# A change to a kernel

A Trainium2 kernel in raw Bass. Each change is traced through the code before it is run; then its result is given, and at the end why.

## The inputs

From the reference program:

~~~python
kernel_name = 'mk_adaln_d1_jaxref_r8_7d505d'
~~~

The reference program's inputs, by name, type and shape:

~~~text
L0_attn_X: float32 [16, 512, 128]
L0_attn_W_in: float32 [772, 128]
L0_attn_conv_w: float32 [512, 4]
L0_attn_conv_b: float32 [512]
L0_attn_dt_bias: float32 [4]
L0_attn_A_log: float32 [4]
L0_attn_D: float32 [4]
L0_attn_norm_w: float32 [256]
L0_attn_W_out: float32 [128, 256]
L0_ffn_Wg: float32 [8, 128]
L0_ffn_W1: float32 [8, 256, 128]
L0_ffn_b1: float32 [8, 256]
L0_ffn_W2: float32 [8, 256, 128]
L0_ffn_b2: float32 [8, 256]
L0_ffn_W3: float32 [8, 128, 256]
L0_ffn_b3: float32 [8, 128]
L0_c: float32 [16, 128]
L0_wmod: float32 [128, 768]
~~~

## The kernel

This version passes the check below. Parts that the changes do not touch are left out, as marked.

~~~python
import math
from contextlib import ExitStack
import concourse.bass as bass
from concourse import mybir
ALU = mybir.AluOpType
ACT = mybir.ActivationFunctionType
AX = mybir.AxisListType
F32 = mybir.dt.float32
F32R = mybir.dt.float32r
BF16 = mybir.dt.bfloat16
U32 = mybir.dt.uint32
I32 = mybir.dt.int32
P = 128
# ... lines 14 to 18 left out
NH = 4
HD = DI // NH
NCT = 4
KC = 4
# ... lines 23 to 27 left out
J = 2 * C
CS = C * 2 * NH
# ... lines 30 to 46 left out
TABLE = (("ident", P), ("upto", P), ("after", P), ("before", P), ("expo", J), ("experts", E), ("conv_w", NCT * KC),
         ("conv_b", NCT), ("norm_w", 2), ("dt_bias", CS), ("a_log", CS), ("d_row", NH), ("ct", B), ("wg", E),
         ("wdt", NH), ("steps", KT), ("lower", (E + 1) * E), ("tile_no", NTILES), ("region", E), ("token", J),
         ("pad", 2), ("turn", LAST), ("dump_from", LAST), ("dump_token", 4), ("b3_expert", 1), ("b3_rest", 2))
NTABLE = sum(n for _, n in TABLE)
def program(nc, d):
    ctx = ExitStack()
    with ctx:
# ... lines 55 to 74 left out
        ident, upto, after, before = part["ident"], part["upto"], part["after"], part["before"]
# ... lines 76 to 102 left out
        da = sb("da", [P, CS])
        mda = sb("mda", [P, C, 2 * NH, P])
        decay = sb("decay", [P, C, 2, NH, P])
# ... lines 106 to 178 left out
        wout = mda[:, 0, 0:2, :]
        wmod = mda[:, 1, 0:6, :]
# ... lines 181 to 194 left out
        dt_psum, dt_taken, neg_abs_ready, exp_neg_ready, da_ready = (sem("dt_psum"), sem("dt_taken"), sem("neg_abs_ready"),
                                                                     sem("exp_neg_ready"), sem("da_ready"))
        in_psum, tap0, tapped, silued = sem("in_psum"), sem("tap0"), sem("tapped"), sem("silued")
        z_psum, z_ready = sem("z_psum"), sem("z_ready")
        mda_ready, seg_psum, decayed, fade_ready = sem("mda_ready"), sem("seg_psum"), sem("decayed"), sem("fade_ready")
# ... lines 200 to 224 left out
        def wait(eng, s, v):
            if v > 0:
                eng.wait_ge(s, v)
        def wide(ap, n):
            return ap.unsqueeze(2).to_broadcast([P, ap.shape[1], n])
        def is_pair(p):
            return 0 <= p < NP
# ... lines 232 to 240 left out
        def _(sp_):
# ... lines 242 to 295 left out
            sp_.dma_start(d["out"][NTOK:NTOK + 3 * TR, :].rearrange("(c p) m -> p c m", p=P),
                          zero[:, :].unsqueeze(1).to_broadcast([P, 6, D])).then_inc(dump_set, 16)
            sp_.dma_start(d["rows"][DUMP:DUMP + 2 * TR, :].rearrange("(c p) m -> p c m", p=P), dump_rows).then_inc(dump_set, 16)
            sp_.wait_ge(gates_out, 16)
            for i in range(-3, 12):
                if is_pair(i):
                    load_gates(i)
                if is_tile(PT * i - 21):
                    load_rows(PT * i - 21)
                if is_tile(PT * i - 20):
                    load_rows(PT * i - 20)
                if is_tile(PT * i - 22):
                    load_weights(PT * i - 22)
                if is_tile(PT * i - 21):
                    load_weights(PT * i - 21)
                if is_tile(PT * i - 19):
                    load_rows(PT * i - 19)
                if is_tile(PT * i - 20):
                    load_weights(PT * i - 20)
                if is_tile(PT * i - 19):
                    load_weights(PT * i - 19)
                if is_tile(PT * i - 18):
                    load_rows(PT * i - 18)
                if is_tile(PT * i - 17):
                    load_rows(PT * i - 17)
                if is_tile(PT * i - 18):
                    load_weights(PT * i - 18)
                if is_pair(i):
                    store_x1(i)
                if is_tile(PT * i - 16):
                    load_rows(PT * i - 16)
                if is_tile(PT * i - 17):
                    load_weights(PT * i - 17)
                if is_pair(i + 3):
                    reload_x(i + 3)
                if is_tile(PT * i - 16):
                    load_weights(PT * i - 16)
                if is_tile(PT * i - 15):
                    load_rows(PT * i - 15)
                if is_tile(PT * i - 14):
                    load_rows(PT * i - 14)
                if is_tile(PT * i - 15):
                    load_weights(PT * i - 15)
            sp_.wait_ge(x1_stored, 16 * NP)
            sp_.wait_ge(dump_set, 32)
            landed(sp_, NTILES - 2)
            landed(sp_, NTILES - 1)
        @block.gpsimd
        def _(pool):
            pool.dma_start(win[:, :], d["win"]).then_inc(win_in, 16)
            nc.gpsimd.memset(pad[:, :, 0:PAY - 1], 0.0)
            nc.gpsimd.memset(dump_rows[:, :, 0:PAY - 1], 0.0)
            nc.gpsimd.memset(zero[:, :], 0.0).then_inc(zero_ready, 1)
            pool.wait_ge(const_ready, 1)
            def power(dst, src):
                return nc.gpsimd.tensor_tensor(out=dst[:, :], in0=src[:, :], in1=expo[:, :], op=ALU.pow)
            def power_norm1(p):
                pool.wait_ge(norm1_var, p + 1)
                wait(pool, xn_ready, p)
                power(rstd1, var1).then_inc(norm1_rstd, 1)
            def power_norm2(p):
                pool.wait_ge(norm2_var, p + 1)
                wait(pool, xn2_ready, p)
                power(rstd2, var2).then_inc(norm2_rstd, 1)
            def power_y(p):
                pool.wait_ge(ms_ready, p + 1)
                wait(pool, x1_ready, p)
                power(rstdy, ms).then_inc(rstdy_ready, 1)
            def weight_by_dt(p, c):
                wait(pool, tok_ready, C * p + c + 1)
                wait(pool, da_ready, p + 1)
                wait(pool, ya_psum, C * p + c - 1)
                nc.gpsimd.tensor_tensor(out=xdt[:, c % 2, :, :].rearrange("p k (h d) -> p k h d", h=NH),
                                        in0=tok[:, c, :, 0:DI].rearrange("p k (h d) -> p k h d", h=NH),
                                        in1=dt[:, c * J:(c + 1) * J].rearrange("p (k h) -> p k h", k=2).unsqueeze(3).to_broadcast([P, 2, NH, HD]),
                                        op=ALU.mult).then_inc(xdt_ready, 1)
            def weight_by_decay(p, c):
                wait(pool, xdt_ready, C * p + c + 1)
                wait(pool, fade_ready, p + 1)
                wait(pool, sn_psum, (C - 1) * p + (0, -1, 1)[c])
                nc.gpsimd.tensor_tensor(out=xdecay[:, c % 2, :, :].rearrange("p k (h d) -> p (k h) d", h=NH),
# ... lines 377 to 387 stand in the diff
                if q >= C:
                    pool.wait_ge(second_ready, p + 1)
                k, j = divmod(2 * q, J)
                for n in (j, j + 1):
                    pool.indirect_dma_start(d["rows"], bass.IndirectOffsetOnAxis(ap=pos[:, k, n:n + 1], axis=0),
                                            payload[:, n, :], None).then_inc(scattered, 16)
            def second_weight(p):
                pool.wait_ge(scattered, 16 * 2 * J * p + 16 * J)
                nc.gpsimd.tensor_copy(payload[:, :, 2 * D], wtop[:, 1, :]).then_inc(second_ready, 1)
            turn_reg = pool.alloc_register("turn_even"), pool.alloc_register("turn_odd")
            def add_out(t):
                if t == 0:
                    pool.wait_ge(dump_set, 32)
                landed(pool, t - 2)
                if t <= NTILES - LAST:
                    landed(pool, t - 1)
                else:
                    pool.wait_ge(turns_ready, 1)
                    n = t - NTILES + LAST
                    if n == 1:
                        pool.reg_add(turn_reg[1], pool.value_load(turn_of[0:1, 1:2], min_val=0, max_val=32 * NTILES), 32)
                    if n < LAST - 1:
                        after_it = pool.value_load(turn_of[0:1, n + 1:n + 2], min_val=0, max_val=32 * NTILES)
                    else:
                        after_it = 0
                    pool.wait_ge(added[(t + 1) % 2], turn_reg[n % 2])
                    pool.reg_add(turn_reg[(n + 1) % 2], after_it, 32)
                pool.wait_ge(x1_stored, 16 * (pair_of_tile(t) + 1))
                pool.wait_ge(xs_in[t % XSR], 16 * (t // XSR + 1))
                pool.wait_ge(ro_ready, t + 1)
                for c in range(2):
                    pool.indirect_dma_start(d["out"], bass.IndirectOffsetOnAxis(ap=xs[:, t % XSR, c, PAY - 1:PAY].bitcast(U32), axis=0),
                                            xs[:, t % XSR, c, 0:D], None, compute_op=ALU.add).then_inc(added[t % 2], 16)
            for i in range(-2, 13):
                if is_pair(i):
                    weight_by_dt(i, 1)
                    weight_by_decay(i, 1)
                if is_tile(PT * i - 27):
                    add_out(PT * i - 27)
                if is_pair(i - 2):
                    scatter(i - 2, 7)
                if is_tile(PT * i - 26):
                    add_out(PT * i - 26)
                if is_pair(i):
                    weight_by_dt(i, 2)
                if is_pair(i + 2):
                    power_norm1(i + 2)
                if is_pair(i):
                    weight_by_decay(i, 2)
                if is_tile(PT * i - 25):
                    add_out(PT * i - 25)
                if is_pair(i):
# ... lines 440 to 448 stand in the diff
                if is_tile(PT * i - 23):
                    add_out(PT * i - 23)
# ... lines 451 to 462 stand in the diff
                if is_tile(PT * i - 21):
                    add_out(PT * i - 21)
                if is_pair(i):
                    power_y(i)
                if is_pair(i - 1):
                    scatter(i - 1, 5)
                if is_tile(PT * i - 20):
                    add_out(PT * i - 20)
                if is_pair(i + 1):
                    weight_by_dt(i + 1, 0)
                if is_pair(i):
                    power_norm2(i)
                if is_pair(i - 1):
                    scatter(i - 1, 6)
                if is_pair(i + 1):
                    weight_by_decay(i + 1, 0)
        @block.scalar
        def _(act):
            act.wait_ge(consts_in, 16 * 3)
            nc.scalar.activation(exp_a[:, :], a_log, ACT.Exp).then_inc(s_act, 1)
            nc.scalar.activation(cs[:, :], ct[:, :], ACT.Silu).then_inc(s_cs, 1)
            def modulations():
                act.wait_ge(s_mod, 1)
                for r in (SA, SB):
                    nc.scalar.activation(mod[:, r, :], FG[:, r * B:(r + 1) * B], ACT.Copy)
                for r in (CA, CB):
                    last = nc.scalar.activation(mod[:, r, :], FG[:, r * B:(r + 1) * B], ACT.Copy, bias=1.0)
                last.then_inc(s_modt, 1)
                act.wait_ge(s_modt, 1)
            def normalise(dst, src, rstd, shift):
                for j in range(J):
                    last = nc.scalar.activation(dst[:, j, :], src[:, j, :], ACT.Identity, bias=shift[:, j:j + 1],
                                                scale=rstd[:, j:j + 1])
                return last
            def modulate(dst, r_shift, r_scale, p):
                for k in range(2):
                    b = 2 * p + k
                    last = nc.scalar.activation(dst[:, k * L:(k + 1) * L], T[:, k, :], ACT.Identity,
                                                bias=mod[:, r_shift, b:b + 1], scale=mod[:, r_scale, b:b + 1])
                return last
            def normalise1(p):
                act.wait_ge(norm1_shift, p + 1)
                wait(act, xt_all, p)
                normalise(xn, x[:, p % XR, :, :], rstd1, shift1).then_inc(xn_ready, 1)
            def normalise2(p):
                act.wait_ge(norm2_shift, p + 1)
                wait(act, h2_psum, p)
                normalise(xn2, x[:, p % XR, :, :], rstd2, shift2).then_inc(xn2_ready, 1)
            def modulate1(p):
                act.wait_ge(xt_all, p + 1)
                wait(act, in_psum, 2 * NCT * p)
                wait(act, z_psum, 4 * p)
                wait(act, dt_psum, p)
                modulate(h, SA, CA, p).then_inc(h_ready, 1)
            def modulate2(p):
                act.wait_ge(h2_psum, p + 1)
                wait(act, h2tok_psum, p)
                wait(act, logit_psum, p)
                modulate(h2, SB, CB, p).then_inc(h2_ready, 1)
            def take_tokens(p, c):
                act.wait_ge(tok_psum, C * p + c + 1)
                wait(act, xdt_ready, C * (p - 1) + c + 1)
                wait(act, xskip_ready, C * (p - 1) + c + 1)
                wait(act, sn_psum, (C - 1) * (p - 1) + min(c + 1, C - 1))
                nc.scalar.activation(tok[:, c, :, :], T[:, :, 0:DI + P], ACT.Copy).then_inc(tok_ready, 1)
            def weight_by_d(p, c):
                act.wait_ge(tok_ready, C * p + c + 1)
                wait(act, y_ready, C * p + c - 1)
                for hh in range(NH):
                    e = slice(hh * HD, (hh + 1) * HD)
                    last = nc.scalar.activation(xskip[:, c % 2, :, e], tok[:, c, :, e], ACT.Copy, scale=d_row[:, hh:hh + 1])
                last.then_inc(xskip_ready, 1)
            def squares(p, c):
                act.wait_ge(y_ready, C * p + c + 1)
                wait(act, sq_ready, C * p + c)
                wait(act, ms_ready, p)
                for k in range(2):
                    last = nc.scalar.activation(square[:, k, :], y[:, c % 2, k, :], ACT.Square,
                                                accum_out=ss[:, k * C + c:k * C + c + 1])
                last.then_inc(sq_ready, 1)
            def take_yt(p, c):
                act.wait_ge(yt_psum, C * p + c + 1)
                wait(act, out_psum, p)
                nc.scalar.activation(yt[:, c, :, :].rearrange("p k e -> p (k e)"), S[:, :], ACT.Copy).then_inc(yt_ready, 1)
            def conv_first(f, n):
                t, k = n // 2, n % 2
                act.wait_ge(in_psum, 2 * NCT * f + n + 1)
                if t <= 2:
                    wait(act, tok_psum, C * f)
                if t >= 2:
                    wait(act, g_psum, f)
                if t == 3:
                    wait(act, yb_psum, (C - 1) * f)
                nc.scalar.activation(xbc[:, t, k, :], T[:, k, :], ACT.Identity, bias=conv_b[:, t:t + 1],
                                     scale=conv_w[:, t * KC + KC - 1:t * KC + KC]).then_inc(tap0, 1)
            def conv_silu(f, t):
                act.wait_ge(tapped, 2 * NCT * f + 2 * t + 2)
                nc.scalar.activation(xbc[:, t, :, :], xbc[:, t, :, :], ACT.Silu).then_inc(silued, 1)
            def z_silu(f, m):
                act.wait_ge(z_psum, 4 * f + m + 1)
                if f == 0 and m == 0:
                    act.wait_ge(gates_out, 16)
                wait(act, y_ready, C * (f - 1) + 2 + 2 * (m % 2))
                nc.scalar.activation(zs[:, 2 * m:2 * m + 2, :].rearrange("p c e -> p (c e)"), (YA, YB)[m % 2][:, :],
                                     ACT.Silu).then_inc(z_ready, 1)
            def edge_exp(f):
                act.wait_ge(edge_psum, f + 1)
                wait(act, yb_taken, (C - 1) * f)
                wait(act, state_ready, (C - 1) * f)
                nc.scalar.activation(edge[:, :, :].rearrange("p k n -> p (k n)"), S[:, 0:2 * CS], ACT.Exp).then_inc(edge_ready, 1)
            def decay_exp(f, m):
                act.wait_ge(seg_psum, J * f + m + 1)
# ... lines 575 to 580 stand in the diff
                nc.scalar.activation(exp_neg[:, :], neg_abs[:, :], ACT.Exp).then_inc(exp_neg_ready, 1)
            def second_tanh(p):
                act.wait_ge(gap_ready, p + 1)
                wait(act, pos_ready, p)
                nc.scalar.activation(tanh[:, :], gap[:, :], ACT.Tanh, scale=0.5).then_inc(tanh_ready, 1)
            def expert_silu(t):
                act.wait_ge(ug_psum, t + 1)
                act.wait_ge(wt_in[t % WR], 16 * (t // WR + 1))
                wait(act, hid_ready, t - 1)
                for f in range(FT):
                    last = nc.scalar.activation(sg[:, t % 2, f * TR:(f + 1) * TR], FG[:, f * TR:(f + 1) * TR], ACT.Silu,
                                                bias=wt[:, t % WR, B12 + f:B12 + f + 1])
                last.then_inc(sg_ready, 1)
            def expert_input(t):
                act.wait_ge(xt_psum, t + 1)
                wait(act, uv_psum, t - 1)
                nc.scalar.activation(xt[:, t % 2, :], FX[:, 0:TR], ACT.Copy).then_inc(xt_ready, 1)
            def load_payload(p):
                act.wait_ge(h2tok_psum, p + 1)
                wait(act, scattered, 16 * 2 * J * p)
                nc.scalar.activation(payload[:, :, 0:D], T[:, :, :].rearrange("p k (c m) -> p (k c) m", c=C),
                                     ACT.Copy).then_inc(h2tok_ready, 1)
                act.wait_ge(gate_b_in[p % 2], 16 * (p // 2 + 1))
                for k in range(2):
                    last = nc.scalar.activation(payload[:, k * C:(k + 1) * C, D:2 * D],
                                                gate_b[:, p % 2, k, :].unsqueeze(1).to_broadcast([P, C, D]), ACT.Copy)
                last.then_inc(payload_ready, 1)
            normalise1(0)
            modulations()
            for i in range(-2, 13):
                if is_tile(PT * i - 24):
                    expert_input(PT * i - 24)
                if is_pair(i - 1):
                    modulate2(i - 1)
                if is_tile(PT * i - 25):
                    expert_silu(PT * i - 25)
                if is_pair(i + 1):
                    conv_first(i + 1, 0)
                    conv_first(i + 1, 1)
                if is_pair(i):
                    weight_by_d(i, 1)
                if is_tile(PT * i - 24):
                    expert_silu(PT * i - 24)
                if is_pair(i + 1):
                    softplus_exp(i + 1)
                if is_pair(i):
                    squares(i, 0)
                    take_yt(i, 0)
                if is_tile(PT * i - 23):
                    expert_input(PT * i - 23)
                if is_pair(i - 1):
                    second_tanh(i - 1)
                    load_payload(i - 1)
                if is_pair(i):
                    weight_by_d(i, 2)
                if is_pair(i + 1):
                    conv_first(i + 1, 2)
                if is_tile(PT * i - 22):
                    expert_input(PT * i - 22)
                if is_tile(PT * i - 23):
                    expert_silu(PT * i - 23)
                if is_tile(PT * i - 21):
                    expert_input(PT * i - 21)
                if is_tile(PT * i - 22):
                    expert_silu(PT * i - 22)
                if is_pair(i + 1):
                    conv_silu(i + 1, 0)
                    conv_first(i + 1, 3)
                if is_tile(PT * i - 20):
                    expert_input(PT * i - 20)
                if 0 < i + 2 < NP:
                    normalise1(i + 2)
                if is_tile(PT * i - 21):
                    expert_silu(PT * i - 21)
                if is_pair(i):
                    take_yt(i, 1)
                if is_pair(i + 1):
                    conv_first(i + 1, 4)
                    conv_silu(i + 1, 1)
                    conv_first(i + 1, 5)
                if is_pair(i):
# ... lines 662 to 667 stand in the diff
                    expert_silu(PT * i - 20)
                if is_tile(PT * i - 19):
                    expert_input(PT * i - 19)
                if is_pair(i):
                    squares(i, 2)
                    take_yt(i, 2)
# ... lines 674 to 688 stand in the diff
                    z_silu(i + 1, 3)
                    conv_silu(i + 1, 3)
                if is_pair(i + 2):
                    modulate1(i + 2)
                if is_pair(i + 1):
                    decay_exp(i + 1, 0)
                    decay_exp(i + 1, 1)
                    decay_exp(i + 1, 2)
                if is_tile(PT * i - 18):
                    expert_input(PT * i - 18)
                if is_pair(i + 1):
                    decay_exp(i + 1, 3)
                    edge_exp(i + 1)
                    decay_exp(i + 1, 4)
                    take_tokens(i + 1, 0)
                    decay_exp(i + 1, 5)
                    decay_exp(i + 1, 6)
                if is_tile(PT * i - 17):
                    expert_input(PT * i - 17)
                if is_pair(i + 1):
                    weight_by_d(i + 1, 0)
                    decay_exp(i + 1, 7)
                if is_tile(PT * i - 18):
                    expert_silu(PT * i - 18)
                if is_pair(i + 1):
                    take_tokens(i + 1, 1)
                if is_pair(i):
                    normalise2(i)
                if is_pair(i + 1):
                    take_tokens(i + 1, 2)
                    take_tokens(i + 1, 3)
        @block.vector
        def _(vec):
            count = [0]
            def link(ins):
                count[0] += 1
                ins.then_inc(vec_step, 1)
                vec.wait_ge(vec_step, count[0])
            def constants():
                vec.wait_ge(consts_in, 16 * 3)
                nc.vector.tensor_copy(before_r[:, :], before)
                nc.vector.tensor_scalar(ones_r[:, :], upto, 0.0, 1.0, ALU.mult, ALU.add)
                for k in range(2):
                    nc.vector.tensor_scalar(woutn[:, k, :], wout[:, k, :], norm_w[:, k:k + 1], None, ALU.mult)
                vec.wait_ge(s_act, 1)
                nc.vector.tensor_scalar(nega[:, :], exp_a[:, :], -1.0, None, ALU.mult).then_inc(const_ready, 1)
            def gate_values():
                vec.wait_ge(gate_psum, 1)
                nc.vector.tensor_scalar(gate_sign, FV[0:B, 0:2 * D], 0.0, 2.0, ALU.is_ge, ALU.mult).then_inc(gate_step, 1)
                vec.wait_ge(gate_step, 1)
                nc.vector.scalar_tensor_tensor(out=gate_raw, in0=gate_sign, scalar=-1.0, in1=FV[0:B, 0:2 * D],
                                               op0=ALU.add, op1=ALU.mult).then_inc(gate_step, 1)
                vec.wait_ge(gate_step, 2)
                nc.vector.tensor_scalar(gate_size, gate_raw, 0.25, None, ALU.max).then_inc(gate_step, 1)
                vec.wait_ge(gate_step, 3)
                nc.vector.scalar_tensor_tensor(out=gate_all, in0=gate_sign, scalar=-1.0, in1=gate_size,
                                               op0=ALU.add, op1=ALU.mult).then_inc(gate_step, 1)
            def moments(src, mean2, var, done):
                for j in range(J):
                    last = nc.vector.bn_stats(stats[:, j, :], src[:, j, :])
                link(last)
                nc.vector.tensor_tensor(out=mean2[:, :], in0=stats[:, :, 1], in1=stats[:, :, 4], op=ALU.add)
                nc.vector.tensor_tensor(out=apart[:, :], in0=stats[:, :, 1], in1=stats[:, :, 4], op=ALU.subtract)
                link(nc.vector.tensor_tensor(out=within[:, :], in0=stats[:, :, 2], in1=stats[:, :, 5], op=ALU.add))
                nc.vector.scalar_tensor_tensor(out=apart[:, :], in0=apart[:, :], scalar=0.25, in1=apart[:, :], op0=ALU.mult, op1=ALU.mult)
                link(nc.vector.tensor_scalar(within[:, :], within[:, :], 1.0 / D, EPS, ALU.mult, ALU.add))
                nc.vector.tensor_tensor(out=var[:, :], in0=within[:, :], in1=apart[:, :], op=ALU.add).then_inc(done, 1)
            def moments1(p):
                vec.wait_ge(x_in[p % XR], 16 * (p // XR + 1))
                moments(x[:, p % XR, :, :], mv1, var1, norm1_var)
            def moments2(p):
                moments(x[:, p % XR, :, :], mv2, var2, norm2_var)
            def shift_norm1(p):
                vec.wait_ge(norm1_rstd, p + 1)
                wait(vec, xn_ready, p)
                nc.vector.scalar_tensor_tensor(out=shift1[:, :], in0=mv1[:, :], scalar=-0.5, in1=rstd1[:, :],
                                               op0=ALU.mult, op1=ALU.mult).then_inc(norm1_shift, 1)
            def shift_norm2(p):
                vec.wait_ge(norm2_rstd, p + 1)
                wait(vec, xn2_ready, p)
# ... lines 769 to 777 left out
            def softplus_rest(f):
# ... lines 779 to 794 left out
                wait(vec, mda_ready, C * f)
                nc.vector.tensor_tensor(out=da[:, :], in0=dt[:, :], in1=nega[:, :], op=ALU.mult).then_inc(da_ready, 1)
# ... lines 797 to 806 left out
            def masked_g(p):
                vec.wait_ge(g_psum, p + 1)
                nc.vector.tensor_tensor(out=gm[:, :, :, :].rearrange("p k c t -> p (k c) t"),
                                        in0=T[:, :, :].rearrange("p k (c t) -> p (k c) t", c=C),
                                        in1=upto[:, :].unsqueeze(1).to_broadcast([P, J, P]), op=ALU.mult).then_inc(gm_ready, 1)
            def keep_fade(p):
                vec.wait_ge(decayed, J * (p + 1))
                wait(vec, xdecay_ready, (C - 1) * p)
                nc.vector.tensor_copy(fade[:, :].rearrange("p (n h) -> p n h", h=NH),
                                      decay[:, :, :, :, P - 1].rearrange("p c k h -> p (c k) h")).then_inc(fade_ready, 1)
                vec.wait_ge(fade_ready, p + 1)
            def mix_chunk(p, c):
                wait(vec, gm_ready, p + 1)
                nc.vector.tensor_tensor(out=decay[:, c, :, :, :], in0=decay[:, c, :, :, :],
                                        in1=gm[:, :, c, :].unsqueeze(2).to_broadcast([P, 2, NH, P]),
                                        op=ALU.mult).then_inc(mixed, 1)
            def next_state(p, c):
# ... lines 824 to 831 left out
                link(nc.vector.tensor_tensor(out=faded[:, :].rearrange("p (h d) -> p h d", d=HD),
                                             in0=state[:, (c - 1) % 2, :].rearrange("p (h d) -> p h d", d=HD),
                                             in1=wide(edge[:, 1, c * J:(c + 1) * J], HD), op=ALU.mult))
# ... lines 835 to 838 left out
            def y_chunk(p, c):
# ... lines 840 to 856 left out
                nc.vector.tensor_tensor(out=ysum[:, :].rearrange("p (h d) -> p h d", d=HD),
                                        in0=YB[:, :].rearrange("p (h d) -> p h d", d=HD),
                                        in1=wide(edge[:, 0, c * J:(c + 1) * J], HD), op=ALU.mult).then_inc(yb_taken, 1)
# ... lines 860 to 865 left out
            def gated_wo(p):
                vec.wait_ge(gate_a_in[p % 2], 16 * (p // 2 + 1))
                wait(vec, out_psum, p)
                nc.vector.tensor_tensor(out=wo[:, :, :, :], in0=woutn[:, :, :].unsqueeze(1).to_broadcast([P, 2, 2, D]),
                                        in1=gate_a[:, p % 2, :, :].unsqueeze(2).to_broadcast([P, 2, 2, D]),
# ... lines 871 to 895 left out
            def which_two(p):
# ... lines 897 to 900 left out
                link(nc.vector.tensor_tensor(out=hot[:, :, :, :].rearrange("p k j e -> p (k j) e"),
                                             in0=experts.unsqueeze(1).to_broadcast([P, 2 * J, E]),
                                             in1=wide(topf[:, :, :].rearrange("p k j -> p (k j)"), E), op=ALU.is_equal))
# ... lines 904 to 913 left out
            def spread_spares():
# ... lines 915 to 919 left out
                nc.vector.scalar_tensor_tensor(out=tile_part[:, 0:E, :], in0=row[:, :, :].rearrange("p j e -> p e j"), scalar=-float(TR),
                                               in1=wide(first_end[:, :], J), op0=ALU.add, op1=ALU.is_lt)
                link(nc.vector.scalar_tensor_tensor(out=mine[:, 0:E, :], in0=row[:, :, :].rearrange("p j e -> p e j"), scalar=float(TR),
                                                    in1=wide(last_start[:, :], J), op0=ALU.add, op1=ALU.is_le))
# ... lines 924 to 926 left out
                link(nc.vector.tensor_tensor(out=seq_part[:, :, :], in0=part["lower"].rearrange("p (a b) -> p a b", a=E + 1),
                                             in1=clash[:, 1:E + 1].unsqueeze(1).to_broadcast([P, E + 1, E]), op=ALU.mult))
# ... lines 929 to 932 left out
            def list_tiles(first, n, newest):
                span = slice(first, first + n)
                link(nc.vector.tensor_tensor(out=tiles_new[:, :], in0=newest[:, :], in1=tiles_then[:, :], op=ALU.subtract))
                link(nc.vector.tensor_tensor(out=seq_part[:, :, :], in0=part["lower"].rearrange("p (a b) -> p a b", a=E + 1),
                                             in1=tiles_new[:, :].unsqueeze(1).to_broadcast([P, E + 1, E]), op=ALU.mult))
                link(nc.vector.tensor_tensor(out=seq_part[:, :, :], in0=seq_part[:, :, :],
                                             in1=tiles_then[:, :].unsqueeze(1).to_broadcast([P, E + 1, E]), op=ALU.add))
# ... lines 940 to 942 left out
                nc.vector.tensor_tensor(out=begun[:, 0:n, :], in0=seq_from[:, :].unsqueeze(1).to_broadcast([P, n, E + 1]),
                                        in1=wide(part["tile_no"][:, span], E + 1), op=ALU.is_le)
# ... lines 945 to 947 left out
                if first + n == NTILES:
                    link(nc.vector.tensor_tensor(out=tile_part[:, 0:n, :], in0=seq_to[:, :].unsqueeze(1).to_broadcast([P, n, E]),
                                                 in1=wide(part["tile_no"][:, span], E), op=ALU.is_le))
# ... lines 951 to 956 left out
                link(nc.vector.scalar_tensor_tensor(out=tile_part[:, 0:n, :], in0=wide(part["tile_no"][:, span], E), scalar=float(TR),
                                                    in1=row_base[:, :].unsqueeze(1).to_broadcast([P, n, E]), op0=ALU.mult, op1=ALU.add))
# ... lines 959 to 961 left out
            def rows(p):
                link(nc.vector.tensor_tensor(out=first_row[:, :], in0=cum[:, :], in1=part["region"], op=ALU.add))
                vec.wait_ge(pos_psum, p + 1)
                link(nc.vector.tensor_tensor(out=row[:, :, :], in0=S[:, 0:J * E].rearrange("p (j e) -> p j e", e=E),
                                             in1=first_row[:, :].unsqueeze(1).to_broadcast([P, J, E]), op=ALU.add))
# ... lines 967 to 969 left out
                link(nc.vector.tensor_tensor(out=row_of[:, :, :, :], in0=hot[:, :, :, :],
                                             in1=row[:, :, :].unsqueeze(1).to_broadcast([P, 2, J, E]), op=ALU.mult))
# ... lines 972 to 986 left out
            def new_tiles(p):
                if p == 0:
                    split_b3()
                if p < NP - 1:
                    link(nc.vector.tensor_tensor(out=full[:, :, :], in0=wide(cum[:, :], KT),
                                                 in1=part["steps"].unsqueeze(1).to_broadcast([P, E, KT]), op=ALU.is_ge))
                else:
# ... lines 994 to 996 left out
                    link(nc.vector.tensor_tensor(out=full[:, :, :], in0=wide(cum_up[:, :], KT),
                                                 in1=part["steps"].unsqueeze(1).to_broadcast([P, E, KT]), op=ALU.is_gt))
# ... lines 999 to 1011 left out
                if p == NP - 1:
                    link(nc.vector.tensor_tensor(out=tile_part[:, 0:n, :], in0=seq_from[:, 0:E].unsqueeze(1).to_broadcast([P, n, E]),
                                                 in1=wide(part["tile_no"][:, span], E), op=ALU.is_ge))
                    link(nc.vector.tensor_tensor(out=tile_part[:, 0:n, :], in0=tile_part[:, 0:n, :], in1=mine[:, 0:n, :], op=ALU.mult))
                    link(nc.vector.tensor_tensor(out=tile_part[:, 0:n, :], in0=tile_part[:, 0:n, :],
                                                 in1=clash[:, 0:E].unsqueeze(1).to_broadcast([P, n, E]), op=ALU.mult))
# ... lines 1018 to 1139 left out
        def _(pe):
# ... lines 1141 to 1162 left out
            def time_steps(f):
                pe.wait_ge(h_ready, f + 1)
                take("S")
                for c in range(C):
                    for k in range(2):
                        o = (2 * c + k) * NH
                        t = k * L + c * P
                        last = nc.tensor.matmul(S[:, o:o + NH], h[:, t:t + P], wdt, start=True, stop=True)
# ... lines 1171 to 1193 left out
            def edges(f):
                pe.wait_ge(da_ready, f + 1)
                take("S")
                nc.tensor.matmul(S[:, 0:CS], upto, da[:, :], start=True, stop=True)
                nc.tensor.matmul(S[:, CS:2 * CS], ones_r[:, :].bitcast(F32), da[:, :], start=True, stop=True).then_inc(edge_psum, 1)
                back["S"] = (edge_ready, f + 1)
            def segments(f, m):
                name = ("YA", "YB")[m % 2]
                pe.wait_ge(mda_ready, C * f + m // 2 + 1)
                take(name)
                nc.tensor.matmul((YA, YB)[m % 2][:, :], after, mda[:, m // 2, (m % 2) * NH:(m % 2 + 1) * NH, :].rearrange("p h t -> p (h t)"),
                                 start=True, stop=True).then_inc(seg_psum, 1)
# ... lines 1206 to 1225 left out
            def intra(p, c):
# ... lines 1227 to 1229 left out
                for k in range(2):
                    for hh in range(NH):
# ... lines 1232 to 1298 left out
            def ranks(p):
                take("S")
                pe.wait_ge(hots_ready, p + 1)
                for j in range(J):
                    nc.tensor.matmul(S[:, (j + 1) * E:(J + 1) * E], ones_r[:, :],
                                     hots[:, j, :].unsqueeze(1).to_broadcast([P, J - j, E]), start=(j == 0), stop=False)
# ... lines 1305 to 1323 left out
            def expert_down(t):
                take("FX")
                pe.wait_ge(sel_ready, pair_of_tile(t) + 1)
                nc.tensor.matmul(FX[:, TR:TR + 2 * D], sel[:, t:t + 1].to_broadcast([BR, P]),
                                 b3_parts[:, :].unsqueeze(1).to_broadcast([BR, 2, D]), start=True, stop=False)
# ... lines 1329 to 1479 left out
def kernel(**inputs):
# ... lines 1481 to 1487 left out
    part = {
        "ident": np.eye(P, dtype=f32),
        "upto": np.triu(np.ones((P, P), f32)),
# ... lines 1491 to 1536 left out
~~~

## The check

Each version is built for the chip and then run in the instruction-level simulator with its race detector on. The run must end, and the outputs must be finite and agree with the reference within bounds. A version can fail by a data race, a semaphore race, a deadlock, NaN or inf, wrong values, a read of memory that it has not written, or a refusal by the build. The simulator fills memory that was never written with NaN and refuses most reads of bytes that still belong to an earlier tile.

## Change 1, to the kernel above

~~~diff
--- before.py
+++ after.py
@@ -377,11 +377,6 @@
                                         in0=xdt[:, c % 2, :, :].rearrange("p k (h d) -> p (k h) d", h=NH),
                                         in1=wide(fade[:, c * J:(c + 1) * J], HD),
                                         op=ALU.mult).then_inc(xdecay_ready, 1)
-            def masked_da(f, c):
-                pool.wait_ge(da_ready, f + 1)
-                wait(pool, seg_psum, J * (f - 1) + 2 * c + 2)
-                nc.gpsimd.tensor_tensor(out=mda[:, c, :, :], in0=upto[:, :].unsqueeze(1).to_broadcast([P, 2 * NH, P]),
-                                        in1=wide(da[:, c * J:(c + 1) * J], P), op=ALU.mult).then_inc(mda_ready, 1)
             def scatter(p, q):
                 pool.wait_ge(payload_ready, p + 1)
                 pool.wait_ge(pos_ready, p + 1)
@@ -440,9 +435,6 @@
                     weight_by_dt(i, 3)
                 if is_tile(PT * i - 24):
                     add_out(PT * i - 24)
-                if is_pair(i + 1):
-                    masked_da(i + 1, 0)
-                    masked_da(i + 1, 1)
                 if is_pair(i - 1):
                     scatter(i - 1, 0)
                     scatter(i - 1, 1)
@@ -451,12 +443,8 @@
                 if is_pair(i - 1):
                     scatter(i - 1, 2)
                     scatter(i - 1, 3)
-                if is_pair(i + 1):
-                    masked_da(i + 1, 2)
                 if is_tile(PT * i - 22):
                     add_out(PT * i - 22)
-                if is_pair(i + 1):
-                    masked_da(i + 1, 3)
                 if is_pair(i - 1):
                     second_weight(i - 1)
                     scatter(i - 1, 4)
@@ -575,6 +563,12 @@
                 wait(act, ya_psum, C * (f - 1) + m // 2 + 1)
                 nc.scalar.activation(decay[:, m // 2, m % 2, :, :].rearrange("p h t -> p (h t)"), (YA, YB)[m % 2][:, :],
                                      ACT.Exp).then_inc(decayed, 1)
+            def masked_da(f, c):
+                act.wait_ge(da_ready, f + 1)
+                wait(act, seg_psum, J * (f - 1) + 2 * c + 2)
+                for n in range(J):
+                    last = nc.scalar.activation(mda[:, c, n, :], upto, ACT.Copy, scale=da[:, c * J + n:c * J + n + 1])
+                last.then_inc(mda_ready, 1)
             def softplus_exp(f):
                 act.wait_ge(neg_abs_ready, f + 1)
                 wait(act, da_ready, f)
@@ -662,6 +656,7 @@
                     weight_by_d(i, 3)
                 if is_pair(i + 1):
                     z_silu(i + 1, 0)
+                    masked_da(i + 1, 0)
                 if is_pair(i):
                     squares(i, 1)
                 if is_tile(PT * i - 20):
@@ -674,15 +669,18 @@
                 if is_pair(i + 1):
                     conv_first(i + 1, 6)
                     conv_silu(i + 1, 2)
+                    masked_da(i + 1, 1)
                     conv_first(i + 1, 7)
                 if is_pair(i):
                     squares(i, 3)
                 if is_pair(i + 1):
                     z_silu(i + 1, 1)
+                    masked_da(i + 1, 2)
                 if is_pair(i):
                     take_yt(i, 3)
                 if is_pair(i + 1):
                     z_silu(i + 1, 2)
+                    masked_da(i + 1, 3)
                 if is_tile(PT * i - 19):
                     expert_silu(PT * i - 19)
                 if is_pair(i + 1):
~~~

### Trace

1. Hunks in order.
 - Pool `masked_da` is deleted; it wrote `mda[:, c]` from `upto` and `da`, waited `da_ready` and `seg_psum`, and incremented `mda_ready`.
 - Two pool call sites are deleted (chunks 0 and 1, then 2 and 3).
 - ACT gains `masked_da`: J activations per chunk into `mda[:, c, n, :]`, same two waits, one `mda_ready` increment.
 - ACT gains four calls: after `z_silu(i + 1, 0)`, after `conv_silu(i + 1, 2)`, after `z_silu(i + 1, 1)`, after `z_silu(i + 1, 2)`.

2. Shapes. `mda` is `[P, C, 2 * NH, P]` with NH = 4, so 8 rows per chunk. Chunks 0 to 3 are called, so C is 4 and `J = 2 * C` is 8. `CS = C * 2 * NH` = 32. First write: c=0, n=0 uses da column 0; middle: c=2, n=3 uses column 19; last: c=3, n=7 uses column 31. This is the column the removed `da[:, c * J:(c + 1) * J]` gave row n. All 8 x 128 elements per chunk are written.

3. Is the instruction legal and equal in value? The Trainium skill's ScalarE page gives `func(scale * in + bias)` with scale as a per-partition pointer. `xskip` already uses `ACT.Copy, scale=d_row[:, hh:hh + 1]`, the same form. Input `upto` is `[P, P]`, output is `[P, 128]`, both in SBUF. With 0/1 entries the product is da or zero, with no approximation to matter. The dtype default of `sb` is left out; `da` meets the table's `upto` in a plain matmul in `edges`, which fits fp32.

4. Who writes the inputs? `upto` comes with the constants, covered by `act.wait_ge(consts_in, 16 * 3)`. `da` comes from VectorE with `.then_inc(da_ready, 1)`, and ACT waits for f + 1: 1 for pair 0, 2 for pair 1. Closed.

5. Could ACT overwrite `mda` too early? `segments(f, m)` reads rows of chunk `m // 2`. For f=1, c=0 the wait is 8*0+0+2 = 2, meaning m=0 and m=1 of pair 0 are finished; for c=3 it is 8. For f=0 the values are -6, -4, -2 and 0, so `wait` skips them, and there is no earlier segment read. ACT has also passed `decay_exp(f - 1, 7)`, which needed 8f segments.

6. Startup aliases: `wout = mda[:, 0, 0:2, :]` and `wmod = mda[:, 1, 0:6, :]`. The pool had `pool.wait_ge(const_ready, 1)`, which ACT lacks. Does VectorE still read `wout` when ACT writes? `constants()` does those reads before `const_ready`. The softplus for pair 0 multiplies by `nega`, which `constants()` produces, so `da_ready` is a later VectorE completion on a strict FIFO queue. For `wmod`, ACT itself has passed `act.wait_ge(s_mod, 1)` in `modulations()`; the matmul lines behind `s_mod` are left out. Gate storage is further covered by `act.wait_ge(gates_out, 16)` in `z_silu(0, 0)`, issued before the first `masked_da`.

7. Reverse direction: VectorE rewrites `da` after `wait(vec, mda_ready, C * f)`. For f=1 that is 4, one increment per chunk. Only the last of eight activations increments; ScalarE is strict FIFO, so seven earlier reads are done. PE waits `C * f + m // 2 + 1`, and chunks 0, 1, 2, 3 are still issued in that order by a single engine. No second incrementer of `mda_ready` remains in the printed code.

8. Did the pool lose an order it used? `weight_by_dt` has its own `da_ready` wait for p + 1. `scatter` has its own payload and position waits. Did anyone use `mda_ready` as proof of pool work? Its printed waiters are `softplus_rest` and `segments`. Reaching 4f concerned the pool's previous round, before it read dt of pair f - 1, so it never protected that dt; the dt guard lies in lines left out.

9. Deadlock? At i = -1, ACT issues `softplus_exp(0)` early, then conv taps 0 to 5 and `z_silu(0, 0)`, then waits `da_ready` 1. The exponential VectorE needs is behind it. `seg_psum` waits concern the previous pair. PE's YA/YB use needs `z_silu` 1 to 3, which wait on z matmuls; `segments` needs chunks that ACT issues before any `decay_exp`. A cycle would need VectorE to place `softplus_rest(f)` after work needing ACT's later items, such as tap 6 or `squares(i, 1)`. The VectorE loop is left out, so this is not settled; `softplus_exp` precedes tap 2 on ACT, and nothing printed forms such a cycle.

10. Weighing: the riskiest access is the first ACT write over `wout`, closed by `act.wait_ge(da_ready, f + 1)` behind VectorE's `constants()`. The residual risk is the unseen VectorE order in step 9. No printed line gives a fault, so the forecast is a pass.

Verdict before the run: it passes the check (chance of passing: 83 in 100).

### Result

The version passed the check. It also gave the right result on a Trainium2 chip.

## Why change 1 passed

A near version deadlocked:

~~~text
DeadlockException: Deadlock detected!
simulate(): machine quiescent with 7 timeline(s) still parked — deadlock:
  Core 0: PE is stuck at I-9696 (EventSemaphore, just before kernel.py:1198): mda_ready (Sem138) is 0 and must be >= 1. Nothing found on this core adds to it.
  Core 0: ACT is stuck at I-4534 (EventSemaphore, just before kernel.py:488): xn_turned (Sem125) is 1 and must be >= 2. PE I-9708 (Matmult, kernel.py:1154) would add 1, but comes 10 instructions after I-9696, where PE is stuck; 6 more instructions would add to it.
[cut]
~~~

From that version to this one:

~~~diff
--- before.py
+++ after.py
@@ -657,4 +657,5 @@
                 if is_pair(i + 1):
                     z_silu(i + 1, 0)
+                    masked_da(i + 1, 0)
                 if is_pair(i):
                     squares(i, 1)
@@ -669,4 +670,5 @@
                     conv_first(i + 1, 6)
                     conv_silu(i + 1, 2)
+                    masked_da(i + 1, 1)
                     conv_first(i + 1, 7)
                 if is_pair(i):
@@ -674,8 +676,10 @@
                 if is_pair(i + 1):
                     z_silu(i + 1, 1)
+                    masked_da(i + 1, 2)
                 if is_pair(i):
                     take_yt(i, 3)
                 if is_pair(i + 1):
                     z_silu(i + 1, 2)
+                    masked_da(i + 1, 3)
                 if is_tile(PT * i - 19):
                     expert_silu(PT * i - 19)
~~~

The riskiest point is the placement of the ACT producer: PE consumes each chunk in `segments`, and ACT later waits for PE. All four added calls, `masked_da(i + 1, 0)` to `masked_da(i + 1, 3)`, precede `modulate1(i + 2)` and every `decay_exp(i + 1, ...)` in ACT's order, and `last.then_inc(mda_ready, 1)` gives one increment per chunk.

The near version lacks just these calls. The message has PE waiting for `mda_ready` 1 at 0, with nothing that adds to it. That is the value of `C * f + m // 2 + 1` at f=0, m=0 in `segments`. ACT holds at `xn_turned` 1 of 2. That is likely `act.wait_ge(xt_all, p + 1)` in `modulate1(1)`, since the missing increment comes from a PE matmul 10 instructions past the stuck wait.

The rule comes from the code and the message: a semaphore wait needs an issued increment, and a definition without calls issues none. Overwrites are held by `wait(act, seg_psum, J * (f - 1) + 2 * c + 2)`. The start-up read of `wout` is finished once `act.wait_ge(da_ready, f + 1)` passes, since `da` needs `nega`, which is produced after those reads on VectorE.

The trace in hindsight. The forecast was right. Step 9 decided it, with steps 5 and 7: chunks issued before any `decay_exp`, four increments per pair, and the `seg_psum` guard. Recounted: waits for f=0 are -6, -4, -2, 0; for f=1 they run from 2 to 8; `decay_exp(f - 1, 7)` needs 8f.

No step that the forecast rests on is proved false, but two details are wrong. Step 1 counts two deleted pool call sites, while the diff deletes three `if` blocks holding four calls, since chunks 2 and 3 had separate blocks. Step 9 puts conv taps 0 to 5 after `softplus_exp(0)`, while `conv_first(i + 1, 0)` and `conv_first(i + 1, 1)` come before it, as the same step's later remark on tap 2 allows. Step 6's readers of `wmod` and its "Gate storage" remark rest on left-out lines, as do step 3's dtype of `mda` and step 9's VectorE order. The passing run settles the deadlock doubt and reports no race at start-up; the chip gave the right result too.

To carry over. When a producer moves to another engine's queue, check that it is actually called there once per awaited increment, and ahead of that engine's waits on work queued behind its consumer. Check also that the new engine inherits the old one's start-up and overwrite guards.
